# A change to a kernel

A Trainium2 kernel in Tile for eight cores. Each change is traced through the code before it is run; then its result is given, and at the end why.

## The inputs

From the reference program:

~~~python
kernel_name = 'mk_flamingo_gated_d1_seqx_r4_2591c2'
~~~

The reference program's inputs, by name, type and shape, before any split over the cores:

~~~text
x: bfloat16 [16, 256, 256]
ctx_1024: bfloat16 [16, 256, 256]
g_xattn: bfloat16 [1]
g_ffn: bfloat16 [1]
L0_xattn_Wq: bfloat16 [256, 256]
L0_xattn_bq: bfloat16 [256]
L0_xattn_Wk: bfloat16 [256, 256]
L0_xattn_bk: bfloat16 [256]
L0_xattn_Wv: bfloat16 [256, 256]
L0_xattn_bv: bfloat16 [256]
L0_xattn_Wo: bfloat16 [256, 256]
L0_xattn_bo: bfloat16 [256]
L0_ffn_Wr: bfloat16 [256, 8]
L0_ffn_br: bfloat16 [8]
L0_ffn_W1: bfloat16 [8, 256, 1024]
L0_ffn_b1: bfloat16 [8, 1024]
L0_ffn_W2: bfloat16 [8, 1024, 256]
L0_ffn_b2: bfloat16 [8, 256]
~~~

## The kernel

This version passes the check below.

~~~python
from concourse import mybir, bass
from concourse.masks import make_identity
from concourse.libnrt import PhysicalAddress, logical_to_physical_core_id
from concourse.kernels.custom_comms.operand import get_peer_info
BF = mybir.dt.bfloat16
F32 = mybir.dt.float32
I32 = mybir.dt.int32
U32 = mybir.dt.uint32
ACT = mybir.ActivationFunctionType
OP = mybir.AluOpType
AX = mybir.AxisListType
NU = 6
NT = 12
NCH = 4
def input_shard_spec():
    s = (("core_a", "core_b", "hbm"), None, None)
    return {"x": s, "ctx_1024": s}
def peer(arm, r):
    l = arm.logical - arm.logical % 8 + r
    return PhysicalAddress.from_phys(logical_to_physical_core_id(l, arm.pa.node_id), arm.pa.node_id)
def kernel(tc, ins, outs):
    nc = tc.nc
    V, S, G, T = nc.vector, nc.scalar, nc.gpsimd, nc.tensor
    with (
        tc.sbuf_pool(name="cst", bufs=1) as cp,
        tc.sbuf_pool(name="E", bufs=1) as ep,
        tc.sbuf_pool(name="wrk", bufs=2) as wp,
        tc.sbuf_pool(name="hbuf", bufs=3) as hp,
        tc.psum_pool(name="pH", bufs=2) as pH,
        tc.psum_pool(name="pM", bufs=2) as pM,
    ):
        pools = {}
        pS_cm = tc.psum_pool(name="pS", bufs=2)
        pools["S"] = pS_cm.__enter__()
        def big(name):
            return pools["S"].tile([128, 2, 512], F32, name=name, tag="S")
        def pg(name):
            return pools["G"].tile([128, 512], F32, name=name, tag="G")
        def ph(name, dt=F32):
            return pH.tile([128, 512 if dt == F32 else 1024], dt, name=name, tag="H")
        def pm(name, dt=F32):
            return pM.tile([128, 512 if dt == F32 else 1024], dt, name=name, tag="M")
        def ct(shape, dt, name):
            return cp.tile(shape, dt, name=name)
        ENG = mybir.EngineType
        sched = tc.manual_schedule(engines={ENG.PE, ENG.Activation, ENG.DVE, ENG.Pool, ENG.SP})
        sched.__enter__()
        warm = ct([128, 1], F32, "warm")
        V.memset(warm[:], 0.0)
        S.activation(warm[:], warm[:], ACT.Sqrt)
        zer = ct([128, 512], BF, "zer")
        V.memset(zer[:], 0.0)
        eps = ct([128, 1], F32, "eps")
        V.memset(eps[:], 1e-5)
        xin, cin = ins["x"], ins["ctx_1024"]
        x_sb = [ct([128, 2, 256], BF, "x_sb%d" % b) for b in range(2)]
        c_sb = [ct([128, 2, 256], BF, "c_sb%d" % b) for b in range(2)]
        W = {n: ct([128, 2, 256], BF, n) for n in ("Wq", "Wk", "Wv", "Wo")}
        def ldw(eng, n):
            eng.dma_start(out=W[n][:], in_=ins["L0_xattn_" + n][:, :].rearrange("(c p) n -> p c n", p=128))
        def ldx(eng, t, src, b):
            eng.dma_start(out=t[b][:], in_=src[b].rearrange("(h p) d -> p h d", p=128))
        brow = ct([4, 128], BF, "brow")
        gg = ct([128, 2], BF, "gg")
        bo = ct([1, 256], BF, "bo")
        Wr = ct([128, 2, 8], BF, "Wr")
        br = ct([128, 8], BF, "br")
        b1n = ct([8, 1024], BF, "b1n")
        b2n = ct([8, 256], BF, "b2n")
        ldx(nc.sync, x_sb, xin, 0)
        ldx(nc.scalar, c_sb, cin, 0)
        ldw(nc.scalar, "Wk")
        ldw(nc.sync, "Wq")
        ldw(nc.sync, "Wv")
        ldx(nc.sync, c_sb, cin, 1)
        ldx(nc.sync, x_sb, xin, 1)
        ldw(nc.sync, "Wo")
        W1 = ct([128, 8, 2, 1024], BF, "W1")
        W2 = ct([128, 8, 8, 256], BF, "W2")
        for e in range(8):
            nc.sync.dma_start(out=W1[:, e], in_=ins["L0_ffn_W1"][e].rearrange("(c p) h -> p c h", p=128))
            nc.sync.dma_start(out=W2[:, e], in_=ins["L0_ffn_W2"][e].rearrange("(c p) d -> p c d", p=128))
        ident = ct([128, 128], BF, "ident")
        ut = ct([128, 128], BF, "ut")
        pidx = ct([128, 1], I32, "pidx")
        io128i = ct([128, 128], I32, "io128i")
        G.memset(ident[:], 0.0)
        G.affine_select(out=ident[:], in_=ident[:], compare_op=OP.not_equal, fill=1.0, base=0, pattern=[[-1, 128]], channel_multiplier=1)
        G.iota(pidx[:], pattern=[[0, 1]], base=0, channel_multiplier=1)
        G.iota(io128i[:], pattern=[[1, 128]], base=0, channel_multiplier=0)
        G.memset(ut[:], 0.0)
        G.affine_select(out=ut[:], in_=ut[:], compare_op=OP.is_ge, fill=1.0, base=0, pattern=[[-1, 128]], channel_multiplier=1)
        nc.gpsimd.dma_start(out=brow[0:2, :], in_=ins["L0_xattn_bq"][:].rearrange("(a b) -> a b", a=2))
        nc.gpsimd.dma_start(out=brow[2:4, :], in_=ins["L0_xattn_bv"][:].rearrange("(a b) -> a b", a=2))
        nc.gpsimd.dma_start(out=gg[:, 0:1], in_=ins["g_xattn"][:].unsqueeze(0).broadcast_to([128, 1]))
        nc.gpsimd.dma_start(out=gg[:, 1:2], in_=ins["g_ffn"][:].unsqueeze(0).broadcast_to([128, 1]))
        nc.gpsimd.dma_start(out=bo[:], in_=ins["L0_xattn_bo"][:].unsqueeze(0))
        nc.gpsimd.dma_start(out=Wr[:], in_=ins["L0_ffn_Wr"][:, :].rearrange("(c p) n -> p c n", p=128))
        nc.gpsimd.dma_start(out=br[:], in_=ins["L0_ffn_br"][:].unsqueeze(0).broadcast_to([128, 8]))
        nc.gpsimd.dma_start(out=b1n[:], in_=ins["L0_ffn_b1"][:, :])
        nc.gpsimd.dma_start(out=b2n[:], in_=ins["L0_ffn_b2"][:, :])
        iom = ct([128, 128, 8], BF, "iom")
        io64 = ct([128, 64, NU], BF, "io64")
        G.tensor_scalar(iom[:], io128i[:].unsqueeze(2).broadcast_to([128, 128, 8]), -256.0, None, OP.add)
        G.tensor_copy(io64[:], io128i[:, 0:64].unsqueeze(2).broadcast_to([128, 64, NU]))
        pm16 = ct([128, 2], F32, "pm16")
        half = ct([128, 1], I32, "half")
        bqk = ct([128, 2], F32, "bqk")
        bvT = ct([128, 2], BF, "bvT")
        tbo = ct([1, 2, 256], BF, "tbo")
        csn = ct([128, 8], F32, "csn")
        def consts1():
            V.tensor_single_scalar(half[:], pidx[:], 16, op=OP.bitwise_and)
            V.tensor_scalar(pm16[:, 1:2], half[:], 1.0 / 16, None, OP.mult)
            V.tensor_scalar(pm16[:, 0:1], pm16[:, 1:2], -1.0, 1.0, OP.mult, OP.add)
        def biases1():
            tpb = ph("tpb", BF)
            T.transpose(tpb[:, 0:4], brow[:], ident[0:4, 0:4])
            V.tensor_copy(bqk[:], tpb[:, 0:2])
            V.tensor_copy(bvT[:], tpb[:, 2:4])
        def biases2():
            p = ph("tbop")
            for k in range(2):
                T.matmul(p[0:1, 0:256], bvT[:, k:k + 1], W["Wo"][:, k], start=k == 0, stop=False)
            T.matmul(p[0:1, 0:256], ones[0:1, 0:1], bo[:], start=False, stop=True)
            for k in range(2):
                T.matmul(p[:, 256:264], ones[:], Wr[:, k], start=k == 0, stop=k == 1)
            V.tensor_scalar(tbo[:], p[0:1, 0:256].unsqueeze(1).broadcast_to([1, 2, 256]), tg[0:1, 0:1], None, OP.mult)
            V.tensor_scalar(csn[:], p[:, 256:264], -1.0, None, OP.mult)
        def ln_stats(src, name):
            st = wp.tile([128, 2, 6], F32, name=name + "st", tag="st")
            mv = wp.tile([128, 2, 2], F32, name=name + "mv", tag="mv")
            for i in range(2):
                V.bn_stats(st[:, i], src(i))
            for i in range(2):
                V.bn_aggr(mv[:, i], st[:, i])
            return mv
        def ln_rstd(mv, name):
            t = wp.tile([128, 2, 1], F32, name=name + "t", tag="nt")
            z = wp.tile([128, 2, 1], F32, name=name + "z", tag="nz")
            a = wp.tile([128, 2, 1], F32, name=name + "a", tag="na")
            y = wp.tile([128, 2, 1], F32, name=name + "y", tag="ny")
            V.tensor_scalar(t[:], mv[:, :, 1:2], 1e-5, None, OP.add)
            V.tensor_scalar(y[:].bitcast(I32), t[:].bitcast(I32), -0.5, 1597463007.0, OP.mult, OP.add)
            V.tensor_scalar(z[:], t[:], -0.5, None, OP.mult)
            yield y
            for _ in range(2):
                V.tensor_tensor(a[:], y[:], y[:], OP.mult)
                yield y
                V.tensor_tensor(a[:], a[:], z[:], OP.mult)
                yield y
                V.scalar_tensor_tensor(y[:], a[:], 1.5, y[:], OP.add, OP.mult)
                yield y
        cT = [ct([128, 2, 256], BF, "cT%d" % b) for b in range(2)]
        xnb = ct([128, 2, 256], BF, "xnb")
        xnT = [ct([128, 2, 256], BF, "xnT%d" % b) for b in range(2)]
        qT = [ct([128, 2, 256], BF, "qT%d" % b) for b in range(2)]
        kT = [ct([128, 2, 2, 256], BF, "kT%d" % b) for b in range(2)]
        vp = [ct([128, 2, 16, 17], BF, "vp%d" % b) for b in range(2)]
        def tr_in(src):
            tp = ph("tp", BF)
            for k in range(2):
                for i in range(2):
                    T.transpose(tp[:, k * 256 + i * 128:k * 256 + i * 128 + 128], src[:, i, k * 128:k * 128 + 128], ident[:])
            return tp
        def evac(eng, dst, src):
            if eng is S:
                S.copy(dst, src)
            else:
                eng.tensor_copy(dst, src)
        def mmk(b, w, src, p):
            for m in range(2):
                for k in range(2):
                    T.matmul(p[m], W[w][:, k, m * 128:m * 128 + 128], src[b][:, k], start=k == 0, stop=k == 1)
        def evk(b, m, p, act):
            for par in range(2):
                if act:
                    S.activation(kT[b][:, par, m], p[m], ACT.Copy, scale=pm16[:, par:par + 1])
                else:
                    V.tensor_scalar(kT[b][:, par, m], p[m], pm16[:, par:par + 1], None, OP.mult)
        def evk2(b, pt, act):
            for par in range(2):
                o = kT[b][:, par].rearrange("p m t -> p (m t)")
                if act:
                    S.activation(o, pt, ACT.Copy, scale=pm16[:, par:par + 1])
                else:
                    V.tensor_scalar(o, pt, pm16[:, par:par + 1], None, OP.mult)
        def evq(b, m, p):
            V.tensor_scalar(qT[b][:, m], p[m], bqk[:, m:m + 1], None, OP.add)
        def mmv(b):
            p = ph("vps")
            for i in range(2):
                for k in range(2):
                    T.matmul(p[:, i * 256:i * 256 + 256], cT[b][:, k, i * 128:i * 128 + 128], W["Wv"][:, k], start=k == 0, stop=k == 1)
            return p
        def evv(b, p):
            V.tensor_scalar(vp[b][:, :, :, 0:16], p[:].rearrange("p (i h d) -> p i h d", i=2, d=16), tg[:, 0:1], None, OP.mult)
        def xnorm(b, mv1, rs1):
            xn = xnb
            for i in range(2):
                V.tensor_scalar(xn[:, i], x_sb[b][:, i], mv1[:, i, 0:1], rs1[:, i], OP.subtract, OP.mult)
            return xn
        E = [ep.tile([128, 2, 16, 256], BF, name="E%d" % b, tag="E%d" % b) for b in range(2)]
        def score_tile(b, g, kc, nd=1):
            m, rp = g // 2, g % 2
            sp = big("sp")
            for i in range(nd):
                T.matmul(sp[:, i], zer[:, 0:128], zer[:], start=True, stop=True)
            for par in range(2):
                for j in range(2):
                    r = 32 * (2 * rp + j)
                    T.matmul(sp[:, j, par * 256:par * 256 + 256], kT[b][r:r + 32, par, m, kc * 128:kc * 128 + 128],
                             qT[b][r:r + 32, m, :], start=True, stop=True, tile_position=(r, 0))
            S.activation(E[b][:, kc, g * 4:g * 4 + 4, :].rearrange("p h q -> p (h q)"),
                         sp[:].rearrange("p a b -> p (a b)"), ACT.Exp, scale=0.25)
        def av(b, o3, h, hd):
            for kc in range(2):
                T.matmul(o3[h][:, hd], E[b][:, kc, hd, h * 128:h * 128 + 128], vp[b][:, kc, hd], start=kc == 0, stop=kc == 1)
        spare = []
        def dm(n=2):
            for _ in range(n):
                T.matmul(spare[-1], zer[:, 0:128], zer[:, 0:240], start=True, stop=True)
        def av_tile():
            t = pm("avp")
            spare.append(t[:, 272:512])
            return t[:, 0:272].rearrange("p (h d) -> p h d", d=17)
        tg = ct([128, 2], F32, "tg")
        x2 = ct([128, 4, 256], F32, "x2")
        mine = [ct([128, 256], BF, "mine%d" % c) for c in range(4)]
        x2Tb = ct([128, 2, 256], F32, "x2Tb")
        rdall = ct([128, 64], F32, "rdall")
        flag = ct([1, 1], I32, "flag")
        def attn_tail(b, o3, aev, hev_, x2e, d):
            aos = []
            tp = ph("aot", BF)
            xp = ph("x2p")
            T.matmul(xp[:], ones[0:1, :], tbo[:].rearrange("p a d -> p (a d)"), start=True, stop=False)
            T.matmul(xp[:], ident[:], x_sb[b][:].rearrange("p h d -> p (h d)"), start=False, stop=False)
            aT = wp.tile([128, 2, 2, 128], BF, name="aT", tag="aT")
            rd = rdall[:, 32 * b:32 * b + 32].rearrange("p (h n o) -> p h n o", h=2, o=1)
            for h in range(2):
                V.reciprocal(rd[:, h], o3[h][:, :, 16:17])
            for h in range(2):
                ao = wp.tile([128, 16, 16], BF, name="ao", tag="ao")
                V.tensor_tensor(ao[:], o3[h][:, :, 0:16], rd[:, h].broadcast_to([128, 16, 16]), OP.mult)
                aos.append(ao[:].rearrange("p h d -> p (h d)"))
            yield 1
            for h in range(2):
                for k in range(2):
                    T.transpose(tp[:, k * 256 + h * 128:k * 256 + h * 128 + 128], aos[h][:, k * 128:k * 128 + 128], ident[:])
            evac(aev, aT[:].rearrange("p k h t -> p (k h t)"), tp[:, 0:512])
            yield 1
            for h in range(2):
                for k in range(2):
                    T.matmul(xp[:, h * 256:h * 256 + 256], aT[:, k, h], W["Wo"][:, k], start=False, stop=h + k == 2)
            st = wp.tile([128, 2, 6], F32, name="l2st", tag="st")
            mv = wp.tile([128, 2, 2], F32, name="l2mv", tag="mv")
            for i in range(2):
                V.bn_stats(st[:, i], xp[:, i * 256:i * 256 + 256])
            for i in range(2):
                V.bn_aggr(mv[:, i], st[:, i])
            yield 1
            xt = ph("x2Tp")
            for dk in range(2):
                o = xt[:, dk * 256:dk * 256 + 256]
                ds_ = slice(dk * 128, dk * 128 + 128)
                for k in range(2):
                    T.matmul(o, W["Wo"][:, k, ds_], aT[:, k].rearrange("p h t -> p (h t)"), start=k == 0, stop=False)
                T.matmul(o, tbo[:, 0, ds_], ones2[:], start=False, stop=False)
                for h in range(2):
                    T.matmul(o[:, h * 128:h * 128 + 128], x_sb[b][:, h, ds_], ident[:], start=False, stop=h == 1)
            x2T = x2Tb
            for dk in range(2):
                evac(hev_, x2T[:, dk], xt[:, dk * 256:dk * 256 + 256])
            evac(x2e, x2[:, 2 * b:2 * b + 2].rearrange("p h d -> p (h d)"), xp[:])
            yield 1
            for rs in ln_rstd(mv, "l2"):
                pass
            d["mv"], d["x2T"], d["rs"] = mv, x2T, rs
            yield 1
        UO = ct([128, 512], BF, "UO")
        ones = ct([128, 128], BF, "ones")
        ones2 = ct([1, 256], BF, "ones2")
        U8 = ct([8, 3, 8], BF, "U8")
        io8 = ct([128, 8], U32, "io8")
        iof = ct([8, NT], F32, "iof")
        thr = ct([8, NU], F32, "thr")
        cB = ct([8, NT], F32, "cB")
        ecol = ct([8, 1], BF, "ecol")
        nbm = ct([128, 8, 8], F32, "nbm")
        b2p = ct([8, 256], BF, "b2p")
        b1T = ct([128, 8, 8, 8], BF, "b1T")
        def consts3():
            V.scalar_tensor_tensor(UO[:, 0:128], ident[:], -512.0, ut[:], OP.mult, OP.add)
            V.tensor_copy(io8[:], io128i[:, 0:8])
        def consts4():
            tp = ph("b1tp", BF)
            for c in range(8):
                T.transpose(tp[:, c * 8:c * 8 + 8], b1n[:, c * 128:c * 128 + 128], ident[0:8, 0:8])
            v = tp[:, 0:64].rearrange("p (c e) -> p c e", e=8)
            V.tensor_tensor(b1T[:], v.unsqueeze(2).broadcast_to([128, 8, 8, 8]), id8[:].unsqueeze(1).broadcast_to([128, 8, 8, 8]), OP.mult)
            V.tensor_scalar(nbm[:], v, -1.0, None, OP.mult)
        def consts5():
            G.tensor_copy(U8[:, 0], ut[0:8, 0:8])
            G.tensor_tensor(U8[:, 1], ut[0:8, 0:8], ident[0:8, 0:8], OP.add)
            G.tensor_scalar(U8[:, 2], ut[0:8, 0:8], 64.0, None, OP.mult)
            G.tensor_copy(iof[:], io128i[0:8, 0:NT])
            G.tensor_scalar(thr[:], iof[:, 0:NU], 64.0, 128.0, OP.mult, OP.add)
            G.tensor_scalar(cB[:], iof[:], -64.0, 640.0, OP.mult, OP.add)
            G.tensor_copy(ecol[:], pidx[0:8, :])
        Wrf = ct([128, 2, 8], F32, "Wrf")
        G.tensor_copy(Wrf[:], Wr[:])
        id8 = ct([128, 8, 8], BF, "id8")
        G.memset(id8[:], 0.0)
        G.affine_select(out=id8[:], in_=id8[:], compare_op=OP.not_equal, fill=1.0, base=0, pattern=[[-1, 8], [1, 8]], channel_multiplier=0)
        xh = ct([128, 4, 256], BF, "xh")
        M = ct([128, 4, 2, 8], BF, "M")
        mx = ct([128, 4, 8], F32, "mx")
        P = ct([128, 4, 128, 8], BF, "P")
        PU = ct([128, 4, 64, NU], BF, "PU")
        gt = ct([128, 4, 8], BF, "gt")
        gT = ct([8, 512], BF, "gT")
        oh = ct([8, NT], BF, "oh")
        ui = ct([1, NT], I32, "ui")
        nbu = ct([128, 8, NT], F32, "nbu")
        wu = ct([128, 4, NT], BF, "wu")
        gu = ct([128, 4, NT], BF, "gu")
        xg = [ct([128, 1408], BF, "xg%d" % k) for k in range(2)]
        GT = ct([128, 11, 512], BF, "GT")
        y = ct([128, 11, 256], BF, "y")
        rkb = ct([8, 512], BF, "rkb")
        nub = ct([8, 1], BF, "nub")
        def logits(b, d):
            c0 = 2 * b
            mv, x2T, rs = d["mv"], d["x2T"], d["rs"]
            L = wp.tile([128, 2, 8], F32, name="L", tag="L")
            ix = wp.tile([128, 2, 8], U32, name="ix", tag="ix")
            lg = ph("lg")
            for h in range(2):
                for k in range(2):
                    T.matmul(lg[:, h * 8:h * 8 + 8], x2T[:, k, h * 128:h * 128 + 128], Wrf[:, k], start=k == 0, stop=k == 1)
            yield 1
            for h in range(2):
                V.scalar_tensor_tensor(L[:, h], csn[:], mv[:, h, 0:1], lg[:, h * 8:h * 8 + 8], OP.mult, OP.add)
            for h in range(2):
                V.scalar_tensor_tensor(L[:, h], L[:, h], rs[:, h], br[:], OP.mult, OP.add)
            for h in range(2):
                V.max(mx[:, c0 + h], L[:, h])
            for h in range(2):
                V.max_index(ix[:, h], mx[:, c0 + h], L[:, h])
            V.tensor_tensor(M[:, c0:c0 + 2], io8[:].unsqueeze(1).unsqueeze(1).broadcast_to([128, 2, 2, 8]),
                            ix[:, :, 0:2].unsqueeze(3).broadcast_to([128, 2, 2, 8]), OP.is_equal)
            if b == 1:
                for h in range(2):
                    V.tensor_scalar(xh[:, c0 + h], x2[:, c0 + h], mv[:, h, 0:1], rs[:, h], OP.subtract, OP.mult)
            if b == 0:
                for h in range(2):
                    G.tensor_scalar(xh[:, h], x2[:, h], mv[:, h, 0:1], rs[:, h], OP.subtract, OP.mult)
            yield 1
        def ranks(b):
            c0 = 2 * b
            wmt = ph("wmt")
            for h in range(2):
                o = wmt[:, h * 8:h * 8 + 8]
                for k in range(2):
                    T.matmul(o, UO[:, 0:128], M[:, c0 + h, k], start=k == 0, stop=c0 + h == 0 and k == 1)
                for c in range(c0 + h):
                    for k in range(2):
                        T.matmul(o, ones[:], M[:, c, k], start=False, stop=c == c0 + h - 1 and k == 1)
            yield 1
            wm = wp.tile([128, 2, 8], BF, name="wm", tag="wm")
            V.tensor_scalar(wm[:], wmt[:, 0:16].rearrange("p (h e) -> p h e", h=2), 256.0, None, OP.add)
            yield 1
            for q in range(2):
                es = slice(4 * q, 4 * q + 4)
                for h in range(2):
                    V.tensor_tensor(P[:, c0 + h, :, es], iom[:, :, es], wm[:, h, es].unsqueeze(1).broadcast_to([128, 128, 4]), OP.is_equal)
                    yield 1
        def gather_mm(gps, cs, qs=(0, 1)):
            for q in qs:
                for k in range(2):
                    for c in cs:
                        T.matmul(gps[q][k][:], xh[:, c, k * 128:k * 128 + 128], P[:, c, :, 4 * q:4 * q + 4].rearrange("p s e -> p e s"),
                                 start=c == 0, stop=c == 3)
        def gather_ev(gps, q):
            V.tensor_copy(xg[0][:, 512 * q:512 * q + 512], gps[q][0][:])
            S.copy(xg[1][:, 512 * q:512 * q + 512], gps[q][1][:])
        def tables():
            st = ph("stp")
            for c in range(4):
                for k in range(2):
                    T.matmul(st[0:8, 8:9], M[:, c, k], ones[:, 0:1], start=c + k == 0, stop=c + k == 4)
            yield 1
            cm = wp.tile([8, NU], F32, name="cm", tag="cm")
            V.tensor_scalar(cm[:], thr[:], st[0:8, 8:9], None, OP.is_lt)
            yield 1
            nu = wp.tile([8, 1], F32, name="nu", tag="nu")
            V.tensor_reduce(nu[:], cm[:], AX.X, OP.add)
            yield 1
            V.tensor_copy(nub[:], nu[:])
            yield 1
            for v in range(3):
                T.matmul(st[0:8, v:v + 1], U8[:, v], nub[:], start=True, stop=True)
            yield 1
            se = wp.tile([8, 3], F32, name="se", tag="se")
            V.tensor_copy(se[:], st[0:8, 0:3])
            lt = wp.tile([8, NT], F32, name="lt", tag="lt")
            V.tensor_scalar(lt[:], iof[:], se[:, 1:2], None, OP.is_lt)
            V.scalar_tensor_tensor(oh[:], iof[:], se[:, 0:1], lt[:], OP.is_ge, OP.mult)
            yield 1
            st2 = ph("stq")
            T.matmul(st2[0:1, 0:NT], ecol[:], oh[:], start=True, stop=True)
            V.tensor_copy(ui[:], st2[0:1, 0:NT])
            yield 1
            rk = ph("rk")
            for c in range(4):
                for k in range(2):
                    T.matmul(rk[0:8, c * 128:512], M[:, c, k], UO[:, 0:512 - 128 * c], start=c + k == 0, stop=c + k == 4)
            B = wp.tile([8, NT], BF, name="B", tag="B")
            V.scalar_tensor_tensor(B[:], cB[:], se[:, 2:3], oh[:], OP.add, OP.mult)
            V.tensor_scalar(rkb[:], rk[0:8, :], 256.0, None, OP.add)
            yield 1
            yield 1
            for c in range(4):
                o = st2[:, 64 + c * NT:64 + (c + 1) * NT]
                T.matmul(o, rkb[:, c * 128:c * 128 + 128], oh[:], start=True, stop=False)
                T.matmul(o, ones[0:8, :], B[:], start=False, stop=True)
            for c in range(8):
                T.matmul(st2[:, 128 + c * NT:128 + c * NT + NT], b1n[:, c * 128:c * 128 + 128], oh[:], start=True, stop=True)
            V.tensor_scalar(wu[:], st2[:, 64:64 + 4 * NT].rearrange("p (h c) -> p h c", h=4), -512.0, None, OP.add)
            V.tensor_scalar(nbu[:], st2[:, 128:128 + 8 * NT].rearrange("p (c u) -> p c u", u=NT), -1.0, None, OP.mult)
            yield 1
        def fetch(u0, wub):
            for j in range(NU):
                r = nc.sync.value_load(ui[0:1, u0 + j:u0 + j + 1], min_val=0, max_val=7)
                nc.sync.dma_start(out=wub[j][:, 0:2048].rearrange("p (c h) -> p c h", c=2),
                                  in_=ins["L0_ffn_W1"][bass.ds(r, 1)].rearrange("o (c p) h -> p (o c) h", p=128))
                nc.sync.dma_start(out=wub[j][:, 2048:4096].rearrange("p (c d) -> p c d", c=8),
                                  in_=ins["L0_ffn_W2"][bass.ds(r, 1)].rearrange("o (c p) d -> p (o c) d", p=128))
        def unit_gather(u0):
            V.tensor_tensor(PU[:], io64[:].unsqueeze(1).broadcast_to([128, 4, 64, NU]),
                            wu[:, :, u0:u0 + NU].unsqueeze(2).broadcast_to([128, 4, 64, NU]), OP.is_equal)
            yield 1
            yield 1
            for k in range(2):
                gp = pm("gp")
                for c in range(4):
                    T.matmul(gp[:, 0:64 * NU], xh[:, c, k * 128:k * 128 + 128], PU[:, c].rearrange("p s e -> p e s"), start=c == 0, stop=c == 3)
                evac((V, S)[k], xg[k][:, 1024:1408], gp[:, 0:64 * NU])
                yield 1
        def gates(b):
            c0 = 2 * b
            cs = slice(c0, c0 + 2)
            dd = wp.tile([128, 2, 1], F32, name="dd", tag="dd")
            V.tensor_tensor(dd[:], mx[:, cs, 1:2], mx[:, cs, 0:1], OP.subtract)
            ee = wp.tile([128, 2, 1], F32, name="ee", tag="ee")
            S.activation(ee[:], dd[:], ACT.Exp)
            yield 1
            gk = wp.tile([128, 2, 2], F32, name="gk", tag="gk")
            V.tensor_scalar(gk[:, :, 0:1], ee[:], 1.0, None, OP.add)
            V.reciprocal(gk[:, :, 0:1], gk[:, :, 0:1])
            yield 1
            V.tensor_scalar(gk[:, :, 0:1], gk[:, :, 0:1], tg[:, 1:2], None, OP.mult)
            V.tensor_tensor(gk[:, :, 1:2], gk[:, :, 0:1], ee[:], OP.mult)
            yield 1
            gm = wp.tile([128, 2, 2, 8], F32, name="gm", tag="gm")
            V.tensor_tensor(gm[:], M[:, cs], gk[:].unsqueeze(3).broadcast_to([128, 2, 2, 8]), OP.mult)
            V.tensor_tensor(gt[:, cs], gm[:, :, 0], gm[:, :, 1], OP.add)
            yield 1
        def pgate(cs):
            for c in cs:
                G.tensor_tensor(P[:, c], P[:, c], gt[:, c].unsqueeze(1).broadcast_to([128, 128, 8]), OP.mult)
        def gates2(u0=0):
            tpg = ph("tpg", BF)
            for c in range(4):
                T.transpose(tpg[0:8, c * 128:c * 128 + 128], gt[:, c], ident[:])
            S.copy(gT[:], tpg[0:8, 0:512])
            yield 1
            gp = ph("gup")
            for c in range(4):
                T.matmul(gp[:, c * NT:c * NT + NT], gT[:, c * 128:c * 128 + 128], oh[:], start=True, stop=True)
            S.copy(gu[:], gp[:, 0:4 * NT].rearrange("p (h c) -> p h c", h=4))
            pugate(u0)
            yield 1
        def pugate(u0):
            G.tensor_tensor(PU[:], PU[:], gu[:, :, u0:u0 + NU].unsqueeze(2).broadcast_to([128, 4, 64, NU]), OP.mult)
        def trans_main():
            for i0 in range(0, 8, 2):
                tp = ph("gtp", BF)
                for c in range(4):
                    for i in range(2):
                        T.transpose(tp[:, i * 512 + c * 128:i * 512 + c * 128 + 128], P[:, c, :, i0 + i], ident[:])
                S.copy(GT[:, i0:i0 + 2].rearrange("p i t -> p (i t)"), tp[:])
                yield 1
        def trans_unit():
            for j in range(NU // 2):
                tp = ph("gtp", BF)
                for c in range(4):
                    o = tp[:, c * 128:c * 128 + 128]
                    T.transpose(o[0:64], PU[:, c, :, 2 * j], ident[:])
                    T.transpose(o[64:128], PU[:, c, :, 2 * j + 1], ident[:], tile_position=(0, 64))
                S.copy(GT[:, 8 + j], tp[:, 0:512])
                yield 1
        def bias2():
            p = pm("b2ps")
            for e0 in (0, 4):
                for c in range(8):
                    for j in range(4):
                        T.matmul(p[32 * j:32 * j + 8, 0:256], b1T[:, c, :, e0 + j], W2[:, e0 + j, c], start=e0 + c == 0, stop=e0 + c == 11,
                                 tile_position=(0, 32 * j))
                    if c % 2:
                        yield 1
            t = [cT[j // 2][0:8, j % 2] for j in range(4)]
            for j in range(4):
                S.copy(t[j], p[32 * j:32 * j + 8, 0:256])
            G.tensor_tensor(t[0], t[0], t[1], OP.add)
            G.tensor_tensor(t[2], t[2], t[3], OP.add)
            G.tensor_tensor(t[0], t[0], t[2], OP.add)
            G.tensor_tensor(b2p[:], t[0], b2n[:], OP.add)
            yield 1
        def moe_main():
            pend = None
            for e in range(9):
                hs = None
                if e < 8:
                    hs = hp.tile([128, 8, 128], BF, name="hs", tag="hs128")
                    for q in range(2):
                        hps = pg("hps")
                        for i in range(4):
                            for k in range(2):
                                c = 4 * q + i
                                T.matmul(hps[:, i * 128:i * 128 + 128], W1[:, e, k, c * 128:c * 128 + 128],
                                         xg[k][:, e * 128:e * 128 + 128], start=k == 0, stop=k == 1)
                        V.tensor_tensor(hs[:, 4 * q:4 * q + 4], hps[:].rearrange("p (c s) -> p c s", s=128),
                                        nbm[:, 4 * q:4 * q + 4, e:e + 1].broadcast_to([128, 4, 128]), OP.max)
                        if q == 0 and pend is not None:
                            yp = pm("yp")
                            for c in range(4):
                                T.matmul(yp[:, 0:256], pend[:, c], W2[:, e - 1, c], start=c == 0, stop=False)
                        yield 1
                if pend is not None:
                    if e == 8:
                        yp = pm("yp")
                    for c in range(4 if e < 8 else 0, 8):
                        T.matmul(yp[:, 0:256], pend[:, c], W2[:, e - 1, c], start=c == 0, stop=c == 7)
                    S.copy(y[:, e - 1], yp[:, 0:256])
                    yield 1
                pend = hs
        def moe_units(u0, wub):
            pend = None
            for j in range(NU // 2 + 1):
                hss = None
                if j < NU // 2:
                    hss = []
                    hst = hp.tile([128, 2, 8, 64], BF, name="hsu", tag="hs128")
                    for t in range(2):
                        u = 2 * j + t
                        hs = hst[:, t]
                        hps = pg("hps")
                        for c in range(8):
                            for k in range(2):
                                T.matmul(hps[:, c * 64:c * 64 + 64], wub[u][:, k * 1024 + c * 128:k * 1024 + c * 128 + 128],
                                         xg[k][:, 1024 + u * 64:1088 + u * 64], start=k == 0, stop=k == 1)
                        V.tensor_tensor(hs, hps[:].rearrange("p (c s) -> p c s", s=64),
                                        nbu[:, :, u0 + u:u0 + u + 1].broadcast_to([128, 8, 64]), OP.max)
                        hss.append(hs)
                        yield 1
                if pend is not None:
                    yp = pm("yp")
                    for c in range(8):
                        for t in range(2):
                            kw = {"tile_position": (0, 64)} if t else {}
                            T.matmul(yp[64 * t:64 * t + 64, 0:256], pend[t][:, c], wub[2 * j - 2 + t][:, 2048 + c * 256:2304 + c * 256],
                                     start=c == 0, stop=c == 7, **kw)
                    S.copy(y[:, 7 + j], yp[:, 0:256])
                    yield 1
                pend = hss
        def comb(c):
            op = pg("outp")
            o = op[:, 0:256]
            T.matmul(o, gT[:, c * 128:c * 128 + 128], b2p[:], start=True, stop=False)
            for i in range(11):
                T.matmul(o, GT[:, i, c * 128:c * 128 + 128], y[:, i], start=False, stop=i == 10)
            V.tensor_tensor(mine[c][:], o, x2[:, c], OP.add)
        def guard():
            t1 = x2Tb[:, 0, 0:64]
            cn = wp.tile([128, 1], F32, name="gcn", tag="gcn")
            cb = wp.tile([128, 1], BF, name="gcb", tag="gcb")
            f1 = wp.tile([1, 1], F32, name="gf1", tag="gf1")
            V.tensor_scalar(t1, rdall[:], 1e-30, None, OP.is_ge)
            yield 1
            V.scalar_tensor_tensor(t1, rdall[:], 1e20, t1, OP.is_le, OP.mult)
            yield 1
            V.tensor_reduce(cn[:], t1, AX.X, OP.add)
            yield 1
            V.tensor_copy(cb[:], cn[:])
            yield 1
            yield 1
            fp = ph("gfp")
            T.matmul(fp[0:1, 0:1], cb[:], ones[:, 0:1], start=True, stop=True)
            T.matmul(fp[0:1, 1:2], nub[:], ones[0:8, 0:1], start=True, stop=True)
            yield 1
            V.tensor_scalar(f1[:], fp[0:1, 0:1], 8192.5, None, OP.is_lt)
            V.scalar_tensor_tensor(flag[:], fp[0:1, 1:2], NU + 0.5, f1[:], OP.is_gt, OP.max)
            yield 1
        def exact_attention(b):
            E[b] = ep.tile([128, 2, 16, 256], BF, name="Ex%d" % b, tag="E%d" % b)
            o3 = [av_tile(), av_tile()]
            for g in range(4):
                for i in range(4):
                    hd = 4 * g + i
                    m, r, par = hd // 8, hd % 8 // 2, hd % 2
                    for h in range(2):
                        qp = ph("xs")
                        T.matmul(qp[:, 0:256], qT[b][32 * r:32 * r + 32, m, h * 128:h * 128 + 128], kT[b][32 * r:32 * r + 32, par, m, :],
                                 start=True, stop=True, tile_position=(32 * r, 0))
                        nm = wp.tile([128, 1], F32, name="nm", tag="nm")
                        V.tensor_reduce(nm[:], qp[:, 0:256], AX.X, OP.max)
                        V.tensor_scalar(nm[:], nm[:], -0.25, None, OP.mult)
                        ex = xnb[:, h]
                        S.activation(ex, qp[:, 0:256], ACT.Exp, bias=nm[:], scale=0.25)
                        tp = ph("xt", BF)
                        for kc in range(2):
                            T.transpose(tp[:, kc * 128:kc * 128 + 128], ex[:, kc * 128:kc * 128 + 128], ident[:])
                        V.tensor_copy(E[b][:, :, hd, h * 128:h * 128 + 128], tp[:, 0:256].rearrange("p (k q) -> p k q", k=2))
                AVb(b, o3, g)
            return o3
        def exact_path():
            for b in range(2):
                d = {}
                run(attn_tail(b, exact_attention(b), V, V, S, d))
                run(logits(b, d))
                run(ranks(b))
                run(gates(b))
            gps = [[pg("gps"), pg("gps")], [pg("gps"), pg("gps")]]
            gather_mm(gps, (0, 1, 2, 3))
            gather_ev(gps, 0)
            gather_ev(gps, 1)
            run(tables())
            pgate((0, 1, 2, 3))
            run(moe_main())
            run(trans_main())
            for u0 in (NU, 0):
                wub = units_alloc()
                fetch(u0, wub)
                run(unit_gather(u0))
                run(gates2(u0))
                run(trans_unit())
                run(moe_units(u0, wub))
                if u0:
                    for c in range(4):
                        op = pg("outp")
                        for i in range(8, 11):
                            T.matmul(op[:, 0:256], GT[:, i, c * 128:c * 128 + 128], y[:, i], start=i == 8, stop=i == 10)
                        V.tensor_tensor(x2[:, c], op[:, 0:256], x2[:, c], OP.add)
            for c in range(4):
                comb(c)
        wub2 = ct([128, 2, 4096], BF, "wub2")
        def units_alloc():
            w = []
            for b in range(2):
                t = ep.tile([128, 2, 4096], BF, name="wub%d" % b, tag="E%d" % b)
                w += [t[:, 0], t[:, 1]]
            return w + [wub2[:, 0], wub2[:, 1]]
        def run(g):
            for _ in g:
                pass
        def weave(a, b, na=1, nb=1):
            da = db = False
            while not (da and db):
                for _ in range(na):
                    if not da and next(a, 0) == 0:
                        da = True
                for _ in range(nb):
                    if not db and next(b, 0) == 0:
                        db = True
        def chain(*gs):
            for g in gs:
                for _ in g:
                    yield 1
        wps = pm("warmps")
        def dummy(n, t=wps):
            for _ in range(n):
                T.matmul(t[:, 0:512], zer[:, 0:128], zer[:], start=True, stop=True)
        consts1()
        consts5()
        V.memset(ones[:], 1.0)
        for b in range(2):
            V.memset(vp[b][:, :, :, 16:17], 1.0)
        V.memset(UO[:, 128:512], 1.0)
        V.memset(ones2[:], 1.0)
        dummy(5)
        mv = ln_stats(lambda i: x_sb[0][:, i], "l1")
        tp = tr_in(c_sb[0])
        S.copy(cT[0][:].rearrange("p k t -> p (k t)"), tp[:, 0:512])
        sd = wp.tile([128, 2, 1], F32, name="sd", tag="sd")
        S.activation(sd[:], mv[:, :, 1:2], ACT.Sqrt, bias=eps[:])
        S.activation(warm[:], warm[:], ACT.Exp)
        rs = wp.tile([128, 2, 1], F32, name="rs0", tag="rs0")
        V.reciprocal(rs[:], sd[:])
        xn = xnorm(0, mv, rs)
        dummy(1)
        kt = big("kp")
        pk = [kt[:, m, 0:256] for m in range(2)]
        mmk(0, "Wk", cT, pk)
        for m in range(2):
            evk(0, m, pk, True)
        dummy(1)
        tp = tr_in(xn)
        V.tensor_copy(xnT[0][:].rearrange("p k t -> p (k t)"), tp[:, 0:512])
        biases1()
        dummy(1)
        qt = big("qp")
        pq = [qt[:, m, 0:256] for m in range(2)]
        mmk(0, "Wq", xnT, pq)
        for m in range(2):
            evq(0, m, pq)
        S.activation(tg[:, 0:1], gg[:, 0:1], ACT.Tanh)
        S.activation(tg[:, 1:2], gg[:, 1:2], ACT.Tanh)
        d0, d1 = {}, {}
        def AVb(b, o3, g):
            for hd in range(4 * g, 4 * g + 4):
                for h in range(2):
                    av(b, o3, h, hd)
        def halves(p):
            return [p[:, 0:256], p[:, 256:512]]
        score_tile(0, 0, 0)
        p = mmv(0)
        mv = ln_stats(lambda i: x_sb[1][:, i], "l1")
        evv(0, p)
        score_tile(0, 0, 1)
        tp = tr_in(c_sb[1])
        V.tensor_copy(cT[1][:].rearrange("p k t -> p (k t)"), tp[:, 0:512])
        score_tile(0, 1, 0)
        rg = ln_rstd(mv, "l1")
        for _ in range(3):
            rs = next(rg)
        pk = ph("kp1")
        mmk(1, "Wk", cT, halves(pk))
        evk2(1, pk[:], False)
        score_tile(0, 1, 1)
        for rs in rg:
            pass
        xn = xnorm(1, mv, rs)
        o0 = [av_tile(), av_tile()]
        AVb(0, o0, 0)
        score_tile(0, 2, 0)
        score_tile(0, 2, 1)
        tp = tr_in(xn)
        V.tensor_copy(xnT[1][:].rearrange("p k t -> p (k t)"), tp[:, 0:512])
        AVb(0, o0, 1)
        score_tile(0, 3, 0)
        pq = ph("qp1")
        mmk(1, "Wq", xnT, halves(pq))
        for m in range(2):
            evq(1, m, halves(pq))
        score_tile(0, 3, 1)
        AVb(0, o0, 2)
        p = mmv(1)
        evv(1, p)
        score_tile(1, 0, 0)
        biases2()
        consts3()
        score_tile(1, 0, 1, 2)
        AVb(0, o0, 3)
        t0 = attn_tail(0, o0, V, V, S, d0)
        next(t0)
        score_tile(1, 1, 0, 2)
        consts4()
        score_tile(1, 1, 1, 2)
        next(t0)
        score_tile(1, 2, 0, 2)
        next(t0)
        o1 = [av_tile(), av_tile()]
        AVb(1, o1, 0)
        score_tile(1, 2, 1, 1)
        next(t0)
        score_tile(1, 3, 0, 2)
        next(t0)
        AVb(1, o1, 1)
        score_tile(1, 3, 1, 2)
        l0 = logits(0, d0)
        next(l0)
        AVb(1, o1, 2)
        dm(9)
        AVb(1, o1, 3)
        t1 = attn_tail(1, o1, S, S, S, d1)
        bb = bias2()
        next(t1)
        pS_cm.__exit__(None, None, None)
        pG_cm = tc.psum_pool(name="pG", bufs=4)
        pools["G"] = pG_cm.__enter__()
        gps = [[pg("gps"), pg("gps")], [pg("gps"), pg("gps")]]
        dummy(3, gps[1][1])
        next(l0)
        next(t1)
        dummy(2, gps[1][1])
        r0 = ranks(0)
        g0 = gates(0)
        next(t1)
        next(r0)
        next(g0)
        next(t1)
        next(r0)
        next(r0)
        next(r0)
        gather_mm(gps, (0, 1), (0,))
        next(t1)
        next(r0)
        next(r0)
        l1 = logits(1, d1)
        next(l1)
        gather_mm(gps, (0, 1), (1,))
        fill = pm("fill")
        dummy(2, fill)
        next(l1)
        r1 = ranks(1)
        next(r1)
        tb = tables()
        next(tb)
        dummy(2, fill)
        next(r1)
        next(r1)
        next(tb)
        next(r1)
        gather_mm(gps, (2, 3), (0,))
        next(tb)
        next(r1)
        next(tb)
        next(r1)
        gather_ev(gps, 0)
        next(tb)
        gather_mm(gps, (2, 3), (1,))
        next(tb)
        gather_ev(gps, 1)
        run(g0)
        pgate((0, 1))
        wub = units_alloc()
        mm = moe_main()
        next(mm)
        run(bb)
        next(tb)
        fetch(0, wub)
        g1 = gates(1)
        next(g1)
        next(mm)
        next(g1)
        next(mm)
        next(g1)
        next(tb)
        run(g1)
        pgate((2, 3))
        weave(mm, chain(tb, unit_gather(0), gates2(), trans_main(), trans_unit(), guard()), 1, 1)
        run(moe_units(0, wub))
        for c in range(4):
            comb(c)
        sched.__exit__(None, None, None)
        fv = nc.values_load(flag[0:1, 0:1], min_val=0, max_val=1)
        with tc.If(fv > 0):
            exact_path()
        allt_ = ep.tile([128, 4, 8, 256], BF, name="allt", tag="E0")
        allt = [allt_[:, c] for c in range(4)]
        O = outs[0][:, :, :].rearrange("(r b) (h p) d -> p r (b h) d", r=8, p=128)
        with tc.collective(replica_groups=[list(range(8))], sems=NCH, shared_outs=[allt_[:]]) as cc:
            for arm in tc.SwitchCoreId([mybir.EngineType.Pool, mybir.EngineType.SP, mybir.EngineType.Activation], n=512):
                r = arm.logical % 8
                tgt = peer(arm, 0)
                if r == 0:
                    cc.wait_entry_barrier(synchronizes=[allt_[:]])
                    tot = sum(bin(get_peer_info(peer(arm, i), tgt).peer_dma_mask).count("1") for i in range(1, 8))
                    for c in range(NCH):
                        (nc.scalar if c % 2 else nc.sync).dma_start(out=O[:, 0, c], in_=mine[c][:])
                    for c in range(NCH):
                        cc.wait_inc(cc.sems[c], tot, acquire=[allt[c]])
                        (nc.scalar if c % 2 else nc.sync).dma_start(out=O[:, 1:8, c], in_=allt[c][:, 1:8])
                    continue
                pi = get_peer_info(arm.pa, tgt)
                for c in range(NCH):
                    cc.remote_dma(allt[c][:, r], mine[c][:], remote_sem=cc.sems[c], pid=pi.peer_pid,
                                  routing_id=pi.peer_routing_id, dma_engine_mask=pi.peer_dma_mask)
        pG_cm.__exit__(None, None, None)
~~~

## The check

Each version is built for the chip and then run in the instruction-level simulator with its race detector on. The run must end, and the outputs must be finite and agree with the reference within bounds. A version can fail by a data race, a semaphore race, a deadlock, NaN or inf, wrong values, a read of memory that it has not written, or a refusal by the build. The simulator fills memory that was never written with NaN and refuses most reads of bytes that still belong to an earlier tile. Tile gives a tile its slot at its first write; tiles of one tag take their slots in the order in which the code first writes them, while other ready work may be reordered; a deadlock over slots is found when the kernel is built. The race detector takes semaphore waits and drains, with what follows from them, as order. Queue order serves between TensorE's matmuls and transposes, except in the row-tile case below; on another engine it does not order a compute instruction's write after an earlier compute instruction's read, whatever the distance. It also counts as data races, when nothing orders them, two engines on one PSUM bank and 32-partition quadrant, reads included; two matmuls from different row tiles of one tiling mode into one bank and quadrant; and two Pool instructions in which different Q7 cores both read or both write the same 16 partitions, the cores being counted from each operand's start partition. A wait on an engine's compute instruction covers its earlier compute instructions. Most reads of SBUF or PSUM bytes last written under another tensor's name are refused, padding included.

## Change 1, to the kernel above

~~~diff
--- before.py
+++ after.py
@@ -200,7 +200,8 @@
             for i in range(2):
                 V.tensor_scalar(xn[:, i], x_sb[b][:, i], mv1[:, i, 0:1], rs1[:, i], OP.subtract, OP.mult)
             return xn
-        E = [ep.tile([128, 2, 16, 256], BF, name="E%d" % b, tag="E%d" % b) for b in range(2)]
+        ET = [ep.tile([128, 8192], BF, name="ET%d" % b, tag="E%d" % b) for b in range(2)]
+        E = [t[:].rearrange("p (k h q) -> p k h q", k=2, h=16) for t in ET]
         def score_tile(b, g, kc, nd=1):
             m, rp = g // 2, g % 2
             sp = big("sp")
@@ -229,7 +230,7 @@
         mine = [ct([128, 256], BF, "mine%d" % c) for c in range(4)]
         x2Tb = ct([128, 2, 256], F32, "x2Tb")
         rdall = ct([128, 64], F32, "rdall")
-        flag = ct([1, 1], I32, "flag")
+        flag = ct([1, 2], I32, "flag")
         def attn_tail(b, o3, aev, hev_, x2e, d):
             aos = []
             tp = ph("aot", BF)
@@ -330,6 +331,7 @@
         y = ct([128, 11, 256], BF, "y")
         rkb = ct([8, 512], BF, "rkb")
         nub = ct([8, 1], BF, "nub")
+        se = ct([8, 3], F32, "se")
         def logits(b, d):
             c0 = 2 * b
             mv, x2T, rs = d["mv"], d["x2T"], d["rs"]
@@ -402,12 +404,12 @@
             for v in range(3):
                 T.matmul(st[0:8, v:v + 1], U8[:, v], nub[:], start=True, stop=True)
             yield 1
-            se = wp.tile([8, 3], F32, name="se", tag="se")
             V.tensor_copy(se[:], st[0:8, 0:3])
             lt = wp.tile([8, NT], F32, name="lt", tag="lt")
             V.tensor_scalar(lt[:], iof[:], se[:, 1:2], None, OP.is_lt)
             V.scalar_tensor_tensor(oh[:], iof[:], se[:, 0:1], lt[:], OP.is_ge, OP.mult)
             yield 1
+        def tables2():
             st2 = ph("stq")
             T.matmul(st2[0:1, 0:NT], ecol[:], oh[:], start=True, stop=True)
             V.tensor_copy(ui[:], st2[0:1, 0:NT])
@@ -582,29 +584,29 @@
             for i in range(11):
                 T.matmul(o, GT[:, i, c * 128:c * 128 + 128], y[:, i], start=False, stop=i == 10)
             V.tensor_tensor(mine[c][:], o, x2[:, c], OP.add)
-        def guard():
-            t1 = x2Tb[:, 0, 0:64]
+        gcb = ct([128, 1], BF, "gcb")
+        def guard1():
+            t1 = wp.tile([128, 64], BF, name="grd", tag="grd")
             cn = wp.tile([128, 1], F32, name="gcn", tag="gcn")
-            cb = wp.tile([128, 1], BF, name="gcb", tag="gcb")
+            V.tensor_scalar(t1[:], rdall[:], 1e-30, None, OP.is_ge)
+            yield 1
+            V.scalar_tensor_tensor(t1[:], rdall[:], 1e20, t1[:], OP.is_le, OP.mult)
+            yield 1
+            V.tensor_reduce(cn[:], t1[:], AX.X, OP.add)
+            yield 1
+            V.tensor_copy(gcb[:], cn[:])
+            yield 1
+        def guard2():
             f1 = wp.tile([1, 1], F32, name="gf1", tag="gf1")
-            V.tensor_scalar(t1, rdall[:], 1e-30, None, OP.is_ge)
-            yield 1
-            V.scalar_tensor_tensor(t1, rdall[:], 1e20, t1, OP.is_le, OP.mult)
-            yield 1
-            V.tensor_reduce(cn[:], t1, AX.X, OP.add)
-            yield 1
-            V.tensor_copy(cb[:], cn[:])
-            yield 1
-            yield 1
             fp = ph("gfp")
-            T.matmul(fp[0:1, 0:1], cb[:], ones[:, 0:1], start=True, stop=True)
+            T.matmul(fp[0:1, 0:1], gcb[:], ones[:, 0:1], start=True, stop=True)
             T.matmul(fp[0:1, 1:2], nub[:], ones[0:8, 0:1], start=True, stop=True)
             yield 1
             V.tensor_scalar(f1[:], fp[0:1, 0:1], 8192.5, None, OP.is_lt)
-            V.scalar_tensor_tensor(flag[:], fp[0:1, 1:2], NU + 0.5, f1[:], OP.is_gt, OP.max)
+            V.scalar_tensor_tensor(flag[:, 0:1], fp[0:1, 1:2], NU + 0.5, f1[:], OP.is_gt, OP.max)
+            V.tensor_copy(flag[:, 1:2], f1[:])
             yield 1
         def exact_attention(b):
-            E[b] = ep.tile([128, 2, 16, 256], BF, name="Ex%d" % b, tag="E%d" % b)
             o3 = [av_tile(), av_tile()]
             for g in range(4):
                 for i in range(4):
@@ -626,41 +628,36 @@
                 AVb(b, o3, g)
             return o3
         def exact_path():
+            ds = [{}, {}]
             for b in range(2):
-                d = {}
-                run(attn_tail(b, exact_attention(b), V, V, S, d))
-                run(logits(b, d))
+                run(attn_tail(b, exact_attention(b), V, V, S, ds[b]))
+                run(logits(b, ds[b]))
                 run(ranks(b))
-                run(gates(b))
             gps = [[pg("gps"), pg("gps")], [pg("gps"), pg("gps")]]
             gather_mm(gps, (0, 1, 2, 3))
             gather_ev(gps, 0)
             gather_ev(gps, 1)
             run(tables())
-            pgate((0, 1, 2, 3))
-            run(moe_main())
-            run(trans_main())
-            for u0 in (NU, 0):
-                wub = units_alloc()
-                fetch(u0, wub)
-                run(unit_gather(u0))
-                run(gates2(u0))
-                run(trans_unit())
-                run(moe_units(u0, wub))
-                if u0:
-                    for c in range(4):
-                        op = pg("outp")
-                        for i in range(8, 11):
-                            T.matmul(op[:, 0:256], GT[:, i, c * 128:c * 128 + 128], y[:, i], start=i == 8, stop=i == 10)
-                        V.tensor_tensor(x2[:, c], op[:, 0:256], x2[:, c], OP.add)
+            run(gates(0))
+        def extra_units():
+            run(gates(1))
+            run(tables2())
+            wub = units_alloc()
+            fetch(NU, wub)
+            run(unit_gather(NU))
+            run(gates2(NU))
+            run(trans_unit())
+            run(moe_units(NU, wub))
             for c in range(4):
-                comb(c)
+                op = pg("outp")
+                for i in range(8, 11):
+                    T.matmul(op[:, 0:256], GT[:, i, c * 128:c * 128 + 128], y[:, i], start=i == 8, stop=i == 10)
+                V.tensor_tensor(x2[:, c], op[:, 0:256], x2[:, c], OP.add)
         wub2 = ct([128, 2, 4096], BF, "wub2")
         def units_alloc():
             w = []
             for b in range(2):
-                t = ep.tile([128, 2, 4096], BF, name="wub%d" % b, tag="E%d" % b)
-                w += [t[:, 0], t[:, 1]]
+                w += [ET[b][:, 0:4096], ET[b][:, 4096:8192]]
             return w + [wub2[:, 0], wub2[:, 1]]
         def run(g):
             for _ in g:
@@ -800,6 +797,7 @@
         next(t1)
         next(r0)
         next(g0)
+        run(guard1())
         next(t1)
         next(r0)
         next(r0)
@@ -830,17 +828,31 @@
         next(r1)
         gather_ev(gps, 0)
         next(tb)
+        gu2 = guard2()
+        next(gu2)
         gather_mm(gps, (2, 3), (1,))
+        run(g0)
         next(tb)
+        run(gu2)
         gather_ev(gps, 1)
-        run(g0)
+        run(tb)
+        sched.__exit__(None, None, None)
+        fv = nc.values_load(flag[0:1, 0:1], min_val=0, max_val=1)
+        with tc.If(fv > 0):
+            fa = nc.values_load(flag[0:1, 1:2], min_val=0, max_val=1)
+            with tc.If(fa > 0):
+                exact_path()
+            extra_units()
+        sched = tc.manual_schedule(engines={ENG.PE, ENG.Activation, ENG.DVE, ENG.Pool, ENG.SP})
+        sched.__enter__()
         pgate((0, 1))
         wub = units_alloc()
+        tb = tables2()
         mm = moe_main()
         next(mm)
-        run(bb)
         next(tb)
         fetch(0, wub)
+        run(bb)
         g1 = gates(1)
         next(g1)
         next(mm)
@@ -850,23 +862,20 @@
         next(tb)
         run(g1)
         pgate((2, 3))
-        weave(mm, chain(tb, unit_gather(0), gates2(), trans_main(), trans_unit(), guard()), 1, 1)
+        weave(mm, chain(tb, unit_gather(0), gates2(), trans_main(), trans_unit()), 1, 1)
         run(moe_units(0, wub))
         for c in range(4):
             comb(c)
         sched.__exit__(None, None, None)
-        fv = nc.values_load(flag[0:1, 0:1], min_val=0, max_val=1)
-        with tc.If(fv > 0):
-            exact_path()
-        allt_ = ep.tile([128, 4, 8, 256], BF, name="allt", tag="E0")
+        allt_ = ET[0][:].rearrange("p (c r d) -> p c r d", c=4, r=8)
         allt = [allt_[:, c] for c in range(4)]
         O = outs[0][:, :, :].rearrange("(r b) (h p) d -> p r (b h) d", r=8, p=128)
-        with tc.collective(replica_groups=[list(range(8))], sems=NCH, shared_outs=[allt_[:]]) as cc:
+        with tc.collective(replica_groups=[list(range(8))], sems=NCH, shared_outs=[ET[0][:]]) as cc:
             for arm in tc.SwitchCoreId([mybir.EngineType.Pool, mybir.EngineType.SP, mybir.EngineType.Activation], n=512):
                 r = arm.logical % 8
                 tgt = peer(arm, 0)
                 if r == 0:
-                    cc.wait_entry_barrier(synchronizes=[allt_[:]])
+                    cc.wait_entry_barrier(synchronizes=[ET[0][:]])
                     tot = sum(bin(get_peer_info(peer(arm, i), tgt).peer_dma_mask).count("1") for i in range(1, 8))
                     for c in range(NCH):
                         (nc.scalar if c % 2 else nc.sync).dma_start(out=O[:, 0, c], in_=mine[c][:])
~~~

### Trace

1. The hunks in order.
   - `ET` replaces the `E` tiles: two [128, 8192] BF tiles under tags E0/E1, with `E` as rearranged views.
   - `flag` grows to [1, 2].
   - `se` becomes a persistent `ct` tile. `tables` is split, and `tables2` holds the `stq`/`rk` part.
   - `guard` becomes `guard1` (a BF `grd` tile, persistent `gcb`) and `guard2` (H tile `gfp`, both flag columns).
   - `exact_attention` loses its fresh E tile.
   - `exact_path` stops after `gates(0)`, and `extra_units` takes the second unit batch.
   - `units_alloc` returns slices of `ET`.
   - The main sequence runs the guards early, leaves the manual schedule, runs nested `If`s, re-enters, and does the MoE afterwards; `run(bb)` moves behind `fetch`.
   - `allt_` becomes a view of `ET[0]`.

2. ET shapes. 8192 = 2·16·256, so `"p (k h q) -> p k h q"` is exact, and 4·8·256 = 8192 for `allt_`. Unit slices 0:4096 and 4096:8192 hold 2048 of W1 and 2048 of W2. Bytes stay 16384 per tag. All writers and readers (Exp, exact copies, weight DMAs, AV and unit matmuls, remote DMAs, final output DMA) now share one name, so no slot change occurs on tags E0/E1 and no byte is read under a foreign name.

3. Is any ET byte read unwritten? Exp writes kc 0..1 and g 0..3, which is everything. `fetch` writes all 4096 columns of each of six units before `moe_units`. The output reads only `allt[c][:, 1:8]`, after `cc.wait_inc(..., acquire=[allt[c]])`. Row 0 is not read. Closed.

4. Which way does the branch go? `rdall` has 64 columns by 128 partitions, so the count is at most 8192. `f1` tests `8192.5 ... is_lt`, hence f1 = 1 always. `flag[:, 0:1]` takes `OP.max` with f1 and is 1; `flag[:, 1:2]` copies f1 and is 1. Both Ifs are taken on every run, as the single If was before. The exact path therefore decides the values, and must be traced.

5. Guard timing. `guard1` runs after the first `next(t1)`, whose `V.reciprocal(rd[:, h], ...)` fills columns 32..63; 0..31 came from t0. All 64 columns exist. The reduce writes F32 `cn` from 0/1 BF inputs; a count of 64 is exact in BF `gcb`. `guard2` needs `nub`, written in the fourth `tables` step. Counting `next(tb)`: one after creation, then 2, 3, 4, and the fifth after `gather_ev(gps, 0)`, before `next(gu2)`. `nub` is present.

6. H slots (two banks). The order is lg, wmt of r1, `stp`, `gfp`. `gfp` needs the bank of wmt, whose last reader is the V add forming `wm`, in r1's second step, issued earlier. `stp` stays in the other bank until step 6 copies `st[0:8, 0:3]`. V then runs `run(g0)`, step 6, `run(gu2)`; PE already issued the fifth-step matmuls and the `gfp` matmuls. No engine's program order waits on something queued behind itself. No bank is shared.

7. Tiles alive across the If. r1 has six yields and six calls; g0, gu2 and tb are exhausted; bb and mm have not begun. `fill` and `o1` have had their last use, and `gps` is read out by `gather_ev(gps, 1)`. So pools H, M, G, wp and hp hold nothing inside the If that is wanted after it. `exact_path` can take four G, two M and two H tiles. A slot cycle is not found.

8. Values on the taken path. `exact_path` rewrites x2, xh, mx, M, P, xg, nub, se, oh and gt of chunks 0..1. P is not gated yet, since `pgate((0, 1))` now follows the If, and `ranks` rewrites P whole anyway. Is P gated twice? `extra_units` calls no `pgate`; the main sequence gates chunks 0,1 once and 2,3 once. Gather happens before gating, as it must.

9. `extra_units`: `gates(1)` fills gt 2..3 before `gates2(NU)` transposes all four. `tables2` reads persistent `se` and `oh`, and writes ui, rkb, wu, nbu. Units 6..11 are fetched and gathered to xg columns 1024:1408, give y[8..10] and GT[8..10], and three matmuls per chunk are added into x2. The main pass then repeats `tables2`, `gates(1)`, PU, gu, GT and y for units 0..5, all by overwriting, and `comb` adds x2. This is the sum formed before. xh was made before x2 is augmented, so the gather is unaffected.

10. `bias2` after the If reads b1T, W2, b2n, which the If leaves alone, and overwrites cT, which the exact path does not read. b2p is ready before `comb`. Its M tile meets no `yp` yet: `next(mm)` reaches only e = 0, q = 0. `fetch` ahead of it only moves SP work.

11. In the second schedule, `tables2` step 1 takes `stq`, step 2 takes `rk`; no other `ph` call falls between, and the third and fourth steps run first in `chain`. Then `gp` uses M and `tpg` uses H, after wu and nbu have read `stq`. The drop of `guard` from the chain only removes an H tile.

12. Is ET[0] hit remotely while units still read it? `shared_outs=[ET[0][:]]` and `synchronizes=[ET[0][:]]` name the tile that the unit matmuls read, so the readiness of core 0 depends on those reads, in place of the earlier slot release. The collective's internals are not printed; the named operand carries the dependency.

13. Legality and space. The F32 to I32 copy into `flag[:, 1:2]` is a VectorE SBUF write. `fa` is loaded after its writer. Growth: `grd` 2·128 B, `se` and `gcb` one padded slot each, against two-slot `se` and `gcb` removed; about 200 B net. A rough total of cst, E, hp and wp comes to around 203 KiB, against the 208 KiB usable that the Trainium skill's SBUF page states; the listed large tiles are unchanged.

14. Weighing. No certain fault was found. The riskiest new access is the remote write into `ET[0]` after unit reads, closed by `shared_outs=[ET[0][:]]`; next comes the nested If between two manual schedules, with no tile held across it. The forecast is a pass, with residual risk in those builder parts.

Verdict before the run: it passes the check (chance of passing: 77 in 100).

### Result

The version passed the check.

## Why change 1 passed

A near version deadlocked:

~~~text
concourse.bass_interp.DeadlockException: Deadlock detected!
Tile wub0_2011 (needed by I-2022, InstDMACopy from kernel.py::437) is waiting for a slot of tag 'E0' of pool 'E' (bufs=1); all of that tag's slots are held by E0_209.
If the tiles on a line above must be live at the same time, raise bufs= for their tag or give some of them another tag.
Core 0, ins I-2023, InstDMACopy from kernel.py::439 deadlocked waiting for instruction I-2022, InstDMACopy from kernel.py::437 to start in instruction I-2023
Core 0, ins I-2033, InstDMACopy from kernel.py::437 deadlocked waiting for instruction I-2023, InstDMACopy from kernel.py::439 to start in instruction I-2033
[cut]
~~~

From that version to this one:

~~~diff
--- before.py
+++ after.py
@@ -201,5 +201,6 @@
                 V.tensor_scalar(xn[:, i], x_sb[b][:, i], mv1[:, i, 0:1], rs1[:, i], OP.subtract, OP.mult)
             return xn
-        E = [ep.tile([128, 2, 16, 256], BF, name="E%d" % b, tag="E%d" % b) for b in range(2)]
+        ET = [ep.tile([128, 8192], BF, name="ET%d" % b, tag="E%d" % b) for b in range(2)]
+        E = [t[:].rearrange("p (k h q) -> p k h q", k=2, h=16) for t in ET]
         def score_tile(b, g, kc, nd=1):
             m, rp = g // 2, g % 2
@@ -657,6 +658,5 @@
             w = []
             for b in range(2):
-                t = ep.tile([128, 2, 4096], BF, name="wub%d" % b, tag="E%d" % b)
-                w += [t[:, 0], t[:, 1]]
+                w += [ET[b][:, 0:4096], ET[b][:, 4096:8192]]
             return w + [wub2[:, 0], wub2[:, 1]]
         def run(g):
@@ -868,13 +868,13 @@
             comb(c)
         sched.__exit__(None, None, None)
-        allt_ = ep.tile([128, 4, 8, 256], BF, name="allt", tag="E0")
+        allt_ = ET[0][:].rearrange("p (c r d) -> p c r d", c=4, r=8)
         allt = [allt_[:, c] for c in range(4)]
         O = outs[0][:, :, :].rearrange("(r b) (h p) d -> p r (b h) d", r=8, p=128)
-        with tc.collective(replica_groups=[list(range(8))], sems=NCH, shared_outs=[allt_[:]]) as cc:
+        with tc.collective(replica_groups=[list(range(8))], sems=NCH, shared_outs=[ET[0][:]]) as cc:
             for arm in tc.SwitchCoreId([mybir.EngineType.Pool, mybir.EngineType.SP, mybir.EngineType.Activation], n=512):
                 r = arm.logical % 8
                 tgt = peer(arm, 0)
                 if r == 0:
-                    cc.wait_entry_barrier(synchronizes=[allt_[:]])
+                    cc.wait_entry_barrier(synchronizes=[ET[0][:]])
                     tot = sum(bin(get_peer_info(peer(arm, i), tgt).peer_dma_mask).count("1") for i in range(1, 8))
                     for c in range(NCH):
~~~

The easiest place to break was the reuse of the attention buffer by the unit weights inside the branch. `exact_path()` writes and reads `E[b]`, and `extra_units()` then calls `units_alloc()` in the same outer `tc.If(fv > 0)`.

In the near version `units_alloc` made a second tile, `ep.tile([128, 2, 4096], ..., tag="E%d" % b)`, in a pool with bufs=1. The message says that `wub0_2011`, needed by the DMA I-2022 of `fetch`, waits for tag 'E0' while `E0_209` holds the slot. I-2023 and I-2033 merely queue behind it.

`E0_209` was made before the branch and was still used inside the nested If. Likely its release could come only after the whole If, because an If is scheduled as one unit, while the new tile wanted the slot inside it. The message names the slot and its holder, but neither the call nor the reason for the late release.

The original kernel fetched inside an If too. There `Ex` was made inside the branch, and the earlier `wub` tile had its last use before it.

This version keeps one `ET` tile per tag, and `w += [ET[b][:, 0:4096], ET[b][:, 4096:8192]]` only slices it. After `ET` no other tile asks for a slot of tag E0 or E1, and reuse is ordered by ordinary dependencies on that tile.

On a chip. No chip run of this version is shown, and a pass in the simulator leaves that open.

The trace in hindsight. The forecast was right. Step 2 decided it: "no slot change occurs on tags E0/E1", though it was argued from names and sizes and did not test slot release across the If. Step 14 is false in "with no tile held across it": `ET[0]` and `ET[1]` are made before the nested If, used inside it and used after it. Step 7 lists H, M, G, wp and hp and omits pool E, where the near version failed. Step 12 rested on collective internals that are not printed; the passing run settles its doubt for the simulator only. Step 13's rough total, recounted, is about 203.9 KiB, and the build accepted it.

To carry over. When a change makes a branch use a tile allocated before it, check whether another tile of the same bufs=1 tag is first written inside that branch. Slicing one long-lived tile removes the slot wait.
